# A change to a kernel

A Trainium2 kernel in raw Bass. Each change is traced through the code before it is run; then its result is given, and at the end why.

## The inputs

From the reference program:

~~~python
kernel_name = 'mk_lm_tower_d1_tok_ids256_r4_82b792'
~~~

The reference program's inputs, by name, type and shape:

~~~text
x: int32 [32, 512]
L0_tok_W: float32 [50257, 64]
L0_attn_qkv_weight: float32 [192, 64]
L0_attn_qkv_bias: float32 [192]
L0_attn_proj_weight: float32 [64, 64]
L0_attn_proj_bias: float32 [64]
L0_attn_bias_table: float32 [255, 8]
L0_ffn_W_gat: float32 [64, 16]
L0_ffn_att_src: float32 [4, 4]
L0_ffn_att_dst: float32 [4, 4]
L0_ffn_b_gat: float32 [16]
L0_ffn_ln_gamma: float32 [16]
L0_ffn_ln_beta: float32 [16]
L0_ffn_W1: float32 [4, 64, 128]
L0_ffn_b1: float32 [4, 128]
L0_ffn_W2: float32 [4, 128, 64]
L0_ffn_b2: float32 [4, 64]
L0_ffn_edge_index: int32 [2, 262144]
~~~

## The kernel

This version passes the check below. Parts that the changes do not touch are left out, as marked.

~~~python
import concourse.bass as bass
from concourse import mybir
from contextlib import ExitStack
import numpy as np
def lm_tower_kernel(nc, x, emb, qkv_w, proj_w, bias_rev, att, w_gat, gat_rows, w1, w2, b2_rows, edges, pos_enc, consts, out):
    f32, bf16, i32 = mybir.dt.float32, mybir.dt.bfloat16, mybir.dt.int32
    ALU, ACT, AX = mybir.AluOpType, mybir.ActivationFunctionType, mybir.AxisListType
    P = 128
    SEQS, SEQ = x.shape
    D = emb.shape[1]
    WIN = SEQ // P
    SHIFT = P // 2
    NH, HD = 8, 8
    NB = SEQS * WIN
    NE = edges.shape[1]
    NT = NE // P
    NX = 4
    HID = 2 * D
    CH = 4
    CE = CH * P
    NCH = NE // CE + NB
    LC = (NCH + 4) * CH
    NS = 8
    TW = NT // NB
    FW = 32
    BIG = float(2 ** 20)
    EMPTY = P << 14
    EPS = 1e-5
    ctx = ExitStack()
    with ctx:
        def sb(name, shape, dt=f32):
            return ctx.enter_context(nc.sbuf_tensor(name, shape, dt))
        def sem(name):
            return ctx.enter_context(nc.semaphore(name))
        edge_list = nc.dram_tensor("edge_list", [P * LC, 1], i32, kind="Internal").ap()
        node_rows = nc.dram_tensor("node_rows", [NB * P, FW], f32, kind="Internal").ap()
        expert_out = nc.dram_tensor("expert_out", [NB * P, NX * D], f32, kind="Internal").ap()
        h_sb = sb("h_sb", [P, NB, D])
        rows_sb = sb("rows_sb", [P, NB, FW])
        big_i = sb("big_i", [P, LC], i32)
        pay_i = sb("pay_i", [P, LC], i32)
        big_f = sb("big_f", [P, LC])
        iota_b = sb("iota_b", [P, P], bf16)
        cst = sb("cst", [P, 5 * P + LC // CH])
        ident, iota_f, upper, ones, flip = (cst[:, k * P:(k + 1) * P] for k in range(5))
# ... lines 46 to 81 left out
        block_of = sb("block_of", [P, LC // CH], i32)
# ... lines 83 to 98 left out
        hh = sb("hh", [HID, NX, SEQ])
        eo = sb("eo", [P, WIN, NX, D])
        gt = sb("gt", [P, WIN, 16])
        ab16 = sb("ab16", [P, WIN, NX], bf16)
        state = sb("state", [P, NB + 1, 12])
        acc = sb("acc", [P, NB + 1, NX, NX + 1])
        src_now = sb("src_now", [P, 4, CH], i32)
        nodes = sb("nodes", [P, 4, CH, FW])
        hot = sb("hot", [P, 2, CH, P])
        hotT = sb("hotT", [P, 2, CH, P])
        hotT_b = sb("hotT_b", [P, 2, CH, P], bf16)
        halves_b = sb("halves_b", [8, 2, CE], bf16)
        top = sb("top", [P, NX])
        dst_in = sb("dst_in", [P, 2, 8])
        fade = sb("fade", [P, 2, NX])
        lg = sb("lg", [P, 2, CH, NX])
        msg = sb("msg", [P, 2, CH, NX, NX + 1])
        ag = sb("ag", [P, NB, 16])
        ag2 = sb("ag2", [P, NB, 16])
        g1 = sb("g1", [P, NB])
        g2 = sb("g2", [P, NB])
        g3 = sb("g3", [P, NB])
        sc = sb("sc", [P, NB, NX])
        wins = sb("wins", [P, NB, NX])
        gate = sb("gate", [P, NB, NX])
        GB = 8
        eb = rows_sb[:, :, :].rearrange("p b f -> p (b f)").rearrange("p (k b e d) -> p k b e d", k=2, b=GB, e=NX)
        psum = [ctx.enter_context(nc.psum_tensor(f"bank{k}", [P, 512], f32)) for k in range(8)]
        count_ps = psum[0:2]
        bank_x, bank_y = psum[6], psum[7]
        names = """apart dve_late dve_chunk dve_end dve_mix const_loaded const_ready ids_loaded edges_loaded eo_free dve_step
            tok_T tok_ready tok_now_ready emb_gathered emb_used hist_oh hist_added hist_done base_mm base_row base_set
            chunk_cmp chunk_sum oh_ready ranked ranks_read counted addr_a addr_b scat_a scat_b edges_sorted
            var_ready log_ready rstd_ready xn_ready xT_mm xT_ready qk_mm v_mm kT_ready q_v_ready s_mm shifted probs pT_mm pT_ready o_mm o_ready oT_mm oT_ready
            proj_mm xn2_ready xT2_mm xT2_ready gat_mm rows_ready rows_out hid_mm hid_ready eo_mm eo_ready eo_out
            sorted_read list_loaded list_ready state_ready src_ready gath_0 gath_1 gath_2 gath_3 hot_ready hotT_mm halves_mm hotT_ready halves_ready
            top_mm top_read dst_ready edge_mm fade_in fade_ready lg_ready weights msg_ready sums_mm
            gvar_ready glog grstd gate_in gate_exp eb_a eb_b eb_used out_ready
            out_done""".split()
        NCH_IT = NCH // 4
        S = {n: sem(n) for n in names}
        class Steps:
            def __init__(self, eng, name, start, it, per):
                self.eng, self.sem, self.start, self.it, self.per, self.n = eng, S[name], start, it, per, 0
            def __call__(self, ins):
                self.n += 1
                ins.then_inc(self.sem, 1)
                base = self.start + self.n
                self.eng.wait_ge(self.sem, base if self.it is None else self.it * self.per + base)
        def apart(eng):
            eng.sem_inc(S["apart"], 1)
        def one(i):
            return bass.ds(i, 1)
        block = ctx.enter_context(nc.Block())
        HIST_IT = NT // 32
        consts_in = 13
        DVE_CH, DVE_MIX = 4 * 9, 2 * 4
        DVE_SEQ = 75
        @block.sync
        def _(sp):
            sp.dma_start(xi[:, :], x).then_inc(S["ids_loaded"], 16)
            sp.dma_start(big_i[:, 0:NT], edges[1:2, :].rearrange("a (p t) -> (a p) t", p=P)).then_inc(S["edges_loaded"], 16)
            sp.dma_start(pay_i[:, 0:NT], edges[0:1, :].rearrange("a (p t) -> (a p) t", p=P)).then_inc(S["edges_loaded"], 16)
            for dst, src in ((cst[:, :], consts[0:P, :]), (pe_sb[:, :, :], pos_enc.rearrange("(w p) d -> p w d", p=P)),
                             (qkvw_sb[:, :], qkv_w), (projw_sb[:, :], proj_w), (w1_sb[:, :, :], w1.rearrange("e k n -> k e n")),
                             (w2_sb[:, :, :], w2.rearrange("e k n -> k e n")), (wg_sb[:, :], w_gat),
                             (b2_sb[:, :, :].rearrange("p e d -> p (e d)"), b2_rows.to_broadcast([P, NX * D])),
                             (att_sb[:, :, :].rearrange("p a b -> p (a b)"), att.to_broadcast([P, 32])),
                             (gr_sb[:, :, :].rearrange("p a b -> p (a b)"), gat_rows.to_broadcast([P, 48])),
                             (hmask[:, :], consts[P:P + D, 0:NH])):
                sp.dma_start(dst, src).then_inc(S["const_loaded"], 16)
            for v in range(2):
                src = bass.AP(tensor=bias_rev.tensor, offset=bias_rev.offset, ap=[[1, P], [2 * P - 1, NH], [1, P]])
                sp.dma_start(rb_sb[:, v, :, :], src).then_inc(S["const_loaded"], 16)
            sp.sem_inc(S["eo_free"], 1)
            with sp.Fori(0, SEQS) as s:
                sp.wait_ge(S["rows_ready"], s + 1)
                sp.dma_start(node_rows.rearrange("(b p) f -> p b f", p=P)[:, bass.ds(s * WIN, WIN), :], rows_sb[:, bass.ds(s * WIN, WIN), :]).then_inc(S["rows_out"], 16)
                sp.wait_ge(S["eo_ready"], s + 1)
                sp.dma_start(expert_out.rearrange("(b p) f -> p b f", p=P)[:, bass.ds(s * WIN, WIN), :], eo[:, :, :, :].rearrange("p w e d -> p w (e d)")).then_inc(S["eo_out"], 16)
                sp.wait_ge(S["eo_out"], s * 16 + 16)
                sp.sem_inc(S["eo_free"], 1)
            sp.wait_ge(S["scat_a"], 16 * NS * (NB + 1))
            sp.wait_ge(S["scat_b"], 16 * NS * (NB + 1))
            sp.wait_ge(S["sorted_read"], 1)
            sp.dma_start(big_i[:, :], edge_list.rearrange("(p t) a -> p (t a)", p=P)).then_inc(S["list_loaded"], 16)
            sp.wait_ge(S["eo_out"], 16 * SEQS)
            with sp.Fori(0, NB // GB // 2) as i:
                for k, loaded in ((0, "eb_a"), (1, "eb_b")):
                    sp.wait_ge(S["eb_used"], i * 2 + k + 1)
                    sp.dma_start(eb[:, k, :, :, :].rearrange("p b e d -> p b (e d)"),
                                 expert_out.rearrange("(b p) f -> p b f", p=P)[:, bass.ds((i * 2 + k) * GB, GB), :]).then_inc(S[loaded], 16)
            sp.wait_ge(S["out_ready"], 1)
            for w in range(WIN - 1):
                sp.dma_start(out[:, w * P + SHIFT:(w + 1) * P + SHIFT, :].rearrange("s p d -> p s d"), h_sb[:, w:NB:WIN, :]).then_inc(S["out_done"], 16)
            sp.dma_start(out[:, SEQ - SHIFT:SEQ, :].rearrange("s p d -> p s d"), h_sb[0:SHIFT, WIN - 1:NB:WIN, :]).then_inc(S["out_done"], 16)
            sp.dma_start(out[:, 0:SHIFT, :].rearrange("s p d -> p s d"), h_sb[SHIFT:P, WIN - 1:NB:WIN, :]).then_inc(S["out_done"], 16)
            sp.wait_ge(S["out_done"], 16 * (WIN + 1))
        @block.gpsimd
        def _(gp):
            def gather_tokens(w):
                gp.indirect_dma_start(emb_now[:, w, :], None, emb, bass.IndirectOffsetOnAxis(ap=tok_now[:, w:w + 1], axis=0)).then_inc(S["emb_gathered"], 16)
            gp.wait_ge(S["const_ready"], 1)
            for k, scattered in ((0, "scat_a"), (1, "scat_b")):
                gp.dma_start(edge_list.rearrange("(p t) a -> p (t a)", p=P)[:, k * LC // 2:(k + 1) * LC // 2],
                             rows_sb[:, :, :].rearrange("p a b -> p (a b)")[:, 0:LC // 2].bitcast(i32)).then_inc(S[scattered], 16 * NS)
            gp.wait_ge(S["scat_a"], 16 * NS)
            gp.wait_ge(S["scat_b"], 16 * NS)
            with gp.Fori(0, SEQS) as s:
                gp.wait_ge(S["tok_now_ready"], s + 1)
                apart(gp)
                for w in range(WIN):
                    gather_tokens(w)
                for w in range(WIN):
                    for b, ready, scattered in ((0, "addr_a", "scat_a"), (1, "addr_b", "scat_b")):
                        gp.wait_ge(S[ready], s * WIN + w + 1)
                        apart(gp)
                        for j in range(NS):
                            gp.indirect_dma_start(edge_list, bass.IndirectOffsetOnAxis(ap=addr_i[:, b, j:j + 1], axis=0), pay_now[:, b, j:j + 1], None).then_inc(S[scattered], 16)
            def gather_nodes(k):
                for j in range(CH):
                    gp.indirect_dma_start(nodes[:, k, j, :], None, node_rows, bass.IndirectOffsetOnAxis(ap=src_now[:, k, j:j + 1], axis=0)).then_inc(S[f"gath_{k}"], 16)
            gp.wait_ge(S["rows_out"], 16 * SEQS)
            with gp.Fori(0, NCH_IT) as i:
                for k in range(4):
                    gp.wait_ge(S["src_ready"], i * 4 + k + 1)
                    gp.wait_ge(S["sums_mm"], i * 4 + k + 1)
                    apart(gp)
                    gather_nodes(k)
            gp.wait_ge(S["src_ready"], NCH + 1)
            gp.wait_ge(S["sums_mm"], NCH + 1)
            gather_nodes(0)
        @block.vector
        def _(dve):
            v = nc.vector
            do = Steps(dve, "dve_step", 0, None, 0)
            dve.wait_ge(S["ids_loaded"], 16)
            do(v.tensor_copy(xf[:, 0:SEQ - SHIFT], xi[:, SHIFT:SEQ]))
            v.tensor_copy(xf[:, SEQ - SHIFT:SEQ], xi[:, 0:SHIFT]).then_inc(S["tok_T"], 1)
            dve.wait_ge(S["const_loaded"], 16 * consts_in)
            v.tensor_copy(iota_b[:, :], iota_f)
            v.tensor_copy(before_b[:, :], upper)
# ... lines 241 to 250 left out
            for h in range(NX):
                v.tensor_tensor(sel_b[:, h, :], ident[0:8, h:h + 1].to_broadcast([8, P]), ident[0:8, h + NX:h + NX + 1].to_broadcast([8, P]), ALU.add)
            v.memset(rows_sb[:, :, :].rearrange("p a b -> p (a b)")[:, 0:LC].bitcast(i32), EMPTY).then_inc(S["const_ready"], 1)
            dve.wait_ge(S["const_ready"], 1)
            dve.wait_ge(S["edges_loaded"], 32)
            tmp_i = h_sb[:, 0:NT // D, :].rearrange("p a b -> p (a b)").bitcast(i32)
            for ids in (big_i[:, 0:NT], pay_i[:, 0:NT]):
# ... lines 258 to 299 left out
            with dve.Fori(0, SEQS) as s:
                do = Steps(dve, "dve_step", pre, s, DVE_SEQ)
                v.tensor_copy(tok_now[:, :].rearrange("p (w a) -> p w a", a=1), tok_i[:, :, one(s)]).then_inc(S["tok_now_ready"], 1)
                def norm(src, dst, k):
                    apart(dve)
                    do(v.bn_stats(stat[:, :], src))
                    apart(dve)
                    do(v.bn_aggr(mv[:, :], stat[:, :]))
                    v.tensor_scalar(rstd[:, :], mv[:, 1:2], EPS, None, ALU.add).then_inc(S["var_ready"], 1)
                    dve.wait_ge(S["rstd_ready"], s * (2 * WIN) + k)
                    return v.tensor_scalar(dst, src, mv[:, 0:1], rstd[:, 0:1], ALU.subtract, ALU.mult)
                def onehots(w, g):
                    dve.wait_ge(S["counted"], s * 16 + w * 4 + g + 1)
                    for j in range(CH):
                        last = v.tensor_scalar(oh[:, g % 2, j, :], iota_b[:, :], big_f[:, one(s * 64 + w * 16 + g * 4 + j)], None, ALU.is_equal)
                    last.then_inc(S["oh_ready"], 1)
# ... lines 316 to 377 left out
                do(v.tensor_copy(rows[:, :, 20:24], ab16[:, :, :]))
                v.tensor_tensor(rows[:, :, 24:28], rows[:, :, 16:20], rows[:, :, 20:24], ALU.subtract).then_inc(S["rows_ready"], 1)
                dve.wait_ge(S["eo_mm"], s + 1)
                dve.wait_ge(S["eo_free"], s + 1)
                for e in range(NX):
                    src = (bank_x, bank_y)[e // 2][:, (e % 2) * 256:(e % 2) * 256 + 256].rearrange("p (w d) -> p w d", w=WIN)
# ... lines 384 to 386 left out
            do = Steps(dve, "dve_late", 0, None, 0)
# ... lines 388 to 393 left out
            v.memset(acc[:, 0:NB, :, 0:1], 1.0)
            v.tensor_copy(acc[:, 0:NB, :, 1:NX + 1], rows_sb[:, :, 0:16].rearrange("p b (h k) -> p b h k", h=NX)).then_inc(S["state_ready"], 1)
            dve.wait_ge(S["state_ready"], 1)
            dve.sem_inc(S["sorted_read"], 1)
            dve.wait_ge(S["list_loaded"], 16)
            do(v.tensor_single_scalar(pay_i[:, :], big_i[:, :], 14, ALU.logical_shift_right))
            do(v.tensor_copy(big_f[:, :], pay_i[:, :]))
            v.tensor_single_scalar(big_i[:, :], big_i[:, :], (1 << 14) - 1, ALU.bitwise_and).then_inc(S["list_ready"], 1)
            def hots(c, k):
                for j in range(CH):
                    last = v.tensor_scalar(hot[:, k % 2, j, :], iota_f, big_f[:, one(c * CH + j)], None, ALU.is_equal)
                last.then_inc(S["hot_ready"], 1)
            hots(0, 0)
            with dve.Fori(0, NCH_IT) as i:
                do = Steps(dve, "dve_chunk", 0, i, DVE_CH)
                for k in range(4):
                    c = i * 4 + k
                    s2 = k % 2
                    b = dve.value_load(block_of[0:1, one(c)], min_val=0, max_val=NB)
                    st = state[:, one(b), :].rearrange("p a f -> p (a f)")
                    hots(c + 1, k + 1)
                    v.tensor_copy(dst_in[:, s2, 0:4], st[:, 8:12])
                    dve.wait_ge(S["top_mm"], c + 1)
                    for q in range(4):
                        last = v.tensor_reduce(top[:, q:q + 1], psum[2 + q][:, :], AX.X, ALU.max)
                    last.then_inc(S["top_read"], 1)
                    dve.wait_ge(S["top_read"], c + 1)
                    do(v.scalar_tensor_tensor(st[:, 0:4], top[:, :], -BIG, st[:, 0:4], ALU.add, ALU.max))
                    do(v.tensor_tensor(lg[:, s2, 0, :], st[:, 0:4], st[:, 8:12], ALU.add))
                    do(v.scalar_tensor_tensor(dst_in[:, s2, 4:8], lg[:, s2, 0, :], 0.2, lg[:, s2, 0, :], ALU.mult, ALU.max))
                    dve.sem_inc(S["dst_ready"], 1)
                    v.tensor_tensor(fade[:, s2, :], st[:, 4:8], dst_in[:, s2, 4:8], ALU.subtract).then_inc(S["fade_in"], 1)
                    dve.wait_ge(S["fade_in"], c + 1)
                    do(v.tensor_scalar(st[:, 4:8], dst_in[:, s2, 4:8], 1.0, None, ALU.mult))
                    dve.wait_ge(S["edge_mm"], c + 1)
                    dst_ps = psum[6][:, 0:32].rearrange("p (j f) -> p j f", j=CH)
                    do(v.tensor_tensor(lg[:, s2, :, :], nodes[:, k, :, 16:20], dst_ps[:, :, 0:4], ALU.add))
                    do(v.scalar_tensor_tensor(lg[:, s2, :, :], lg[:, s2, :, :], 0.2, lg[:, s2, :, :], ALU.mult, ALU.max))
                    do(v.tensor_tensor(lg[:, s2, :, :], lg[:, s2, :, :], dst_ps[:, :, 4:8], ALU.subtract))
                    v.tensor_scalar(lg[:, s2, :, :], lg[:, s2, :, :], 20.0, None, ALU.min).then_inc(S["lg_ready"], 1)
                    dve.wait_ge(S["weights"], c + 1)
                    for h in range(NX):
                        last = v.tensor_tensor(msg[:, s2, :, h, 1:NX + 1], nodes[:, k, :, 4 * h:4 * h + 4], msg[:, s2, :, h, 0:1].to_broadcast([P, CH, NX]), ALU.mult)
                    last.then_inc(S["msg_ready"], 1)
                    ac = acc[:, one(b), :, :].rearrange("p a h f -> p (a h) f")
                    dve.wait_ge(S["fade_ready"], c + 1)
                    do(v.tensor_tensor(ac, ac, fade[:, s2, :].rearrange("p (h a) -> p h a", a=1).to_broadcast([P, NX, NX + 1]), ALU.mult))
                    dve.wait_ge(S["sums_mm"], c + 5)
                    do(v.tensor_tensor(ac, ac, psum[7][:, 0:20].rearrange("p (h f) -> p h f", h=NX), ALU.add))
                assert do.n == DVE_CH, do.n
            do = Steps(dve, "dve_end", 0, None, 0)
            def wide(ap):
                return ap.rearrange("p (b a) -> p b a", a=1)
            dve.sem_inc(S["eb_used"], 2)
            w4 = acc[:, 0:NB, :, 0:1].rearrange("p b h a -> p b (h a)")
            do(v.tensor_scalar(sc[:, :, :], w4, 1e-16, None, ALU.add))
# ... lines 450 to 458 left out
            do(v.tensor_reduce(g1[:, :], ag2[:, :, :], AX.X, ALU.add))
            v.tensor_scalar(g1[:, :], g1[:, :], 1.0 / 16, EPS, ALU.mult, ALU.add).then_inc(S["gvar_ready"], 1)
            dve.wait_ge(S["grstd"], 1)
            do(v.tensor_tensor(ag[:, :, :], ag[:, :, :], wide(g1[:, :]).to_broadcast([P, NB, 16]), ALU.mult))
# ... lines 463 to 487 left out
                do = Steps(dve, "dve_mix", 0, i, DVE_MIX)
# ... lines 489 to 501 left out
        def _(act):
            a = nc.scalar
            with act.Fori(0, SEQS) as s:
                def root(k):
                    act.wait_ge(S["var_ready"], s * (2 * WIN) + k)
                    a.activation(rstd[:, :], rstd[:, :], ACT.Ln).then_inc(S["log_ready"], 1)
                    act.wait_ge(S["log_ready"], s * (2 * WIN) + k)
                    a.activation(rstd[:, :], rstd[:, :], ACT.Exp, scale=-0.5).then_inc(S["rstd_ready"], 1)
                for w in range(WIN):
                    n = s * WIN + w
                    root(2 * w + 1)
                    act.wait_ge(S["xT_mm"], n + 1)
                    a.activation(xT[0:D, :], bank_x[0:D, 0:P], ACT.Copy).then_inc(S["xT_ready"], 1)
                    act.wait_ge(S["qk_mm"], n + 1)
                    a.activation(kT[:, :], bank_y[0:D, P:2 * P], ACT.Copy).then_inc(S["kT_ready"], 1)
                    act.wait_ge(S["shifted"], n + 1)
                    a.activation(pr[:, :, :], pr[:, :, :], ACT.Exp).then_inc(S["probs"], 1)
                    act.wait_ge(S["pT_mm"], n + 1)
                    for k in range(2):
                        last = a.activation(prT[:, 4 * k:4 * k + 4, :], psum[4 + k][:, :].rearrange("p (h k) -> p h k", h=4), ACT.Copy)
                    last.then_inc(S["pT_ready"], 1)
                    act.wait_ge(S["oT_mm"], n + 1)
                    a.activation(oT[0:D, :], bank_x[0:D, 192:192 + P], ACT.Copy).then_inc(S["oT_ready"], 1)
                    root(2 * w + 2)
                    act.wait_ge(S["xT2_mm"], n + 1)
                    a.activation(xT2[0:D, w, :], bank_x[0:D, 320:320 + P], ACT.Copy).then_inc(S["xT2_ready"], 1)
                act.wait_ge(S["hid_mm"], s + 1)
                for e in range(NX):
                    last = a.activation(hh[:, e, :], psum[2 + e][:, :], ACT.Gelu)
                last.then_inc(S["hid_ready"], 1)
            def sources(c, k):
                a.activation(src_now[:, k % 4, :], big_i[:, bass.ds(c * CH, CH)], ACT.Copy).then_inc(S["src_ready"], 1)
            def turned(c, k):
                act.wait_ge(S["hotT_mm"], c + 1)
                a.activation(hotT[:, k % 2, :, :], psum[0][:, :], ACT.Copy)
                a.activation(hotT_b[:, k % 2, :, :], psum[0][:, :], ACT.Copy).then_inc(S["hotT_ready"], 1)
                act.wait_ge(S["halves_mm"], c + 1)
                a.activation(halves_b[:, k % 2, :], psum[1][0:8, :], ACT.Copy).then_inc(S["halves_ready"], 1)
            act.wait_ge(S["list_ready"], 1)
            for k in range(3):
                sources(k, k)
            turned(0, 0)
            with act.Fori(0, NCH_IT) as i:
                for k in range(4):
                    c = i * 4 + k
                    sources(c + 3, k + 3)
                    turned(c + 1, k + 1)
                    act.wait_ge(S["fade_in"], c + 1)
                    a.activation(fade[:, k % 2, :], fade[:, k % 2, :], ACT.Exp).then_inc(S["fade_ready"], 1)
                    act.wait_ge(S["lg_ready"], c + 1)
                    a.activation(msg[:, k % 2, :, :, 0:1].rearrange("p j h a -> p (j h) a"), lg[:, k % 2, :, :].rearrange("p j (h a) -> p (j h) a", a=1), ACT.Exp).then_inc(S["weights"], 1)
            act.wait_ge(S["gvar_ready"], 1)
            a.activation(g1[:, :], g1[:, :], ACT.Ln).then_inc(S["glog"], 1)
            act.wait_ge(S["glog"], 1)
            a.activation(g1[:, :], g1[:, :], ACT.Exp, scale=-0.5).then_inc(S["grstd"], 1)
            act.wait_ge(S["gate_in"], 1)
            a.activation(g2[:, :], g2[:, :], ACT.Exp).then_inc(S["gate_exp"], 1)
        @block.tensor
        def _(pe):
            t = nc.tensor
            pe.wait_ge(S["tok_T"], 1)
            pe.wait_ge(S["const_loaded"], 16 * consts_in)
            pe.wait_ge(S["const_ready"], 1)
            for w in range(WIN):
                last = t.transpose(bank_x[:, w * SEQS:(w + 1) * SEQS], xf[:, w * P:(w + 1) * P], ident[0:SEQS, 0:SEQS])
# ... lines 567 to 570 left out
            with pe.Fori(0, HIST_IT) as i:
                for g in range(8):
                    pe.wait_ge(S["hist_oh"], i * 8 + g + 1)
                    t.matmul(count_ps[g % 2][:, :], ones_b[:, :], oh[:, g % 2, :, :], start=False, stop=True, skip_group_check=True).then_inc(S["hist_added"], 1)
            t.transpose(bank_y[0:SEQS, 0:SEQS], xf[:, 0:SEQS], ident[0:SEQS, 0:SEQS]).then_inc(S["hist_done"], 1)
            pe.wait_ge(S["base_mm"], 1)
            t.matmul(bank_x[:, 0:P], rowb[:, :], upper, start=True, stop=True).then_inc(S["base_row"], 1)
            pe.wait_ge(S["chunk_cmp"], 1)
            t.matmul(bank_x[:, :], ones_b[:, :], cmp_b[:, 0:512], start=True, stop=True)
            t.matmul(bank_y[:, 0:LC // CH - 512], ones_b[:, :], cmp_b[:, 512:], start=True, stop=True).then_inc(S["chunk_sum"], 1)
            pe.wait_ge(S["base_set"], 1)
            for k in range(2):
                t.matmul(count_ps[k][:, :], ident, hist[:, 4 * k:4 * k + 4, :], start=True, stop=True, skip_group_check=True)
            pe.sem_inc(S["counted"], 2)
            with pe.Fori(0, SEQS) as s:
                def rank(w, g):
                    pe.wait_ge(S["oh_ready"], s * 16 + w * 4 + g + 1)
                    t.matmul(count_ps[g % 2][:, :], before_b[:, :], oh[:, g % 2, :, :], start=False, stop=True, skip_group_check=True).then_inc(S["ranked"], 1)
                def count(w, g):
                    pe.wait_ge(S["ranks_read"], s * 16 + w * 4 + g + 1)
                    t.matmul(count_ps[g % 2][:, :], notbefore_b[:, :], oh[:, g % 2, :, :], start=False, stop=True, skip_group_check=True).then_inc(S["counted"], 1)
                for w in range(WIN):
# ... lines 593 to 623 left out
                    apart(pe)
                    t.transpose(bank_x[0:D, 192:192 + P], on[:, :], ident).then_inc(S["oT_mm"], 1)
                    pe.wait_ge(S["oT_ready"], n + 1)
                    t.matmul(bank_y[:, 384:384 + D], oT[:, :], projw_sb[:, :], start=True, stop=True).then_inc(S["proj_mm"], 1)
                    count(w, 2)
                    pe.wait_ge(S["xn2_ready"], n + 1)
                    apart(pe)
                    t.transpose(bank_x[0:D, 320:320 + P], xn2[:, :], ident).then_inc(S["xT2_mm"], 1)
                    count(w, 3)
                pe.wait_ge(S["xT2_ready"], s * WIN + WIN)
# ... lines 634 to 643 left out
                        c = (e % 2) * 256 + w * D
                        last = t.matmul((bank_x, bank_y)[e // 2][:, c:c + D], hh[:, e, w * P:(w + 1) * P], w2_sb[:, e, :], start=True, stop=True)
                last.then_inc(S["eo_mm"], 1)
            def turn(c, k, gathers):
                pe.wait_ge(S["hot_ready"], c + 1)
                for j in range(CH):
                    last = t.transpose(psum[0][:, j * P:(j + 1) * P], hot[:, k % 2, j, :], ident)
                last.then_inc(S["hotT_mm"], 1)
                pe.wait_ge(S[f"gath_{k % 4}"], gathers * (16 * CH))
                for j in range(CH):
                    last = t.transpose(psum[1][0:8, j * P:(j + 1) * P], nodes[:, k % 4, j, 20:28], ident)
                last.then_inc(S["halves_mm"], 1)
            def tops(c, k):
                pe.wait_ge(S["hotT_ready"], c + 1)
                pe.wait_ge(S["halves_ready"], c + 1)
                for h in range(NX):
                    t.matmul(psum[2 + h][:, :], bigi_b[:, :], hotT_b[:, k % 2, :, :], start=True, stop=False)
                    last = t.matmul(psum[2 + h][:, :], sel_b[:, h, :], halves_b[:, k % 2, :], start=False, stop=True)
                last.then_inc(S["top_mm"], 1)
            pe.sem_inc(S["sums_mm"], 4)
            pe.wait_ge(S["state_ready"], 1)
            turn(0, 0, 1)
            tops(0, 0)
            with pe.Fori(0, NCH_IT) as i:
                for k in range(4):
                    c = i * 4 + k
                    turn(c + 1, k + 1, i + 1 + (k + 1) // 4)
                    pe.wait_ge(S["dst_ready"], c + 1)
                    for j in range(CH):
                        last = t.matmul(psum[6][:, j * 8:(j + 1) * 8], hotT[:, k % 2, j, :], dst_in[:, k % 2, :], start=True, stop=True)
                    last.then_inc(S["edge_mm"], 1)
                    tops(c + 1, k + 1)
                    pe.wait_ge(S["msg_ready"], c + 1)
                    for j in range(CH):
                        last = t.matmul(psum[7][:, 0:20], hot[:, k % 2, j, :], msg[:, k % 2, j, :, :], start=j == 0, stop=j == CH - 1)
                    last.then_inc(S["sums_mm"], 1)
def kernel(**inputs):
    import concourse.bacc as bacc
    from concourse.bass_utils import run_bass_kernel_spmd as run
    f = {k: np.ascontiguousarray(a) for k, a in inputs.items()}
    seq, d, p = 512, 64, 128
    lc = 4 * (262144 // 512 + 128 + 4)
    pos = np.arange(seq, dtype=np.float32)[:, None]
    k = np.arange(d)
    inv = np.power(np.float32(10000.0), -((k - k % 2).astype(np.float32) / np.float32(d))).astype(np.float32)
    angle = pos * inv
    pos_enc = np.roll(np.where(k % 2 == 0, np.sin(angle), np.cos(angle)).astype(np.float32), -p // 2, axis=0)
    top = np.concatenate([np.eye(p), np.tile(np.arange(p), (p, 1)), np.triu(np.ones((p, p)), 1), np.ones((p, p)), np.eye(p)[::-1],
                          np.tile(np.arange(lc // 4), (p, 1))], axis=1)
    mask = np.zeros((d, top.shape[1]))
    mask[np.arange(d), np.arange(d) // 8] = 8 ** -0.5
    consts = np.concatenate([top, mask]).astype(np.float32)
    arrays = {
        "x": f["x"], "emb": f["L0_tok_W"],
        "qkv_w": np.concatenate([f["L0_attn_qkv_weight"].T, f["L0_attn_qkv_bias"][None]]),
        "proj_w": np.concatenate([f["L0_attn_proj_weight"].T, f["L0_attn_proj_bias"][None]]),
        "bias_rev": np.ascontiguousarray(f["L0_attn_bias_table"][::-1].T),
        "att": np.concatenate([f["L0_ffn_att_src"].reshape(1, 16), f["L0_ffn_att_dst"].reshape(1, 16)], axis=1),
        "w_gat": f["L0_ffn_W_gat"],
        "gat_rows": np.concatenate([f["L0_ffn_b_gat"], f["L0_ffn_ln_gamma"], f["L0_ffn_ln_beta"]])[None],
        "w1": np.concatenate([f["L0_ffn_W1"], f["L0_ffn_b1"][:, None]], axis=1),
        "w2": f["L0_ffn_W2"], "b2_rows": f["L0_ffn_b2"].reshape(1, 256), "edges": f["L0_ffn_edge_index"],
        "pos_enc": pos_enc, "consts": consts,
    }
    nc = bacc.Bacc("TRN2", target_bir_lowering=False, num_devices=1)
    args = [nc.dram_tensor("in_" + n, a.shape, mybir.dt.from_np(a.dtype), kind="ExternalInput").ap() for n, a in arrays.items()]
    out = nc.dram_tensor("out_0", (32, 512, 64), mybir.dt.float32, kind="ExternalOutput").ap()
    lm_tower_kernel(nc, *args, out)
    r = run(nc, [{"in_" + n: np.ascontiguousarray(a) for n, a in arrays.items()}], core_ids=[0])
    return r.results[0]["out_0"]
~~~

## The check

Each version is built for the chip and then run in the instruction-level simulator with its race detector on. The run must end, and the outputs must be finite and agree with the reference within bounds. A version can fail by a data race, a semaphore race, a deadlock, NaN or inf, wrong values, a read of memory that it has not written, or a refusal by the build. The simulator fills memory that was never written with NaN and refuses most reads of bytes that still belong to an earlier tile.

## Change 1, to the kernel above

~~~diff
--- before.py
+++ after.py
@@ -19,7 +19,7 @@
     CH = 4
     CE = CH * P
     NCH = NE // CE + NB
-    LC = (NCH + 4) * CH
+    LC = (NCH + 8) * CH
     NS = 8
     TW = NT // NB
     FW = 32
@@ -102,19 +102,21 @@
         ab16 = sb("ab16", [P, WIN, NX], bf16)
         state = sb("state", [P, NB + 1, 12])
         acc = sb("acc", [P, NB + 1, NX, NX + 1])
-        src_now = sb("src_now", [P, 4, CH], i32)
-        nodes = sb("nodes", [P, 4, CH, FW])
-        hot = sb("hot", [P, 2, CH, P])
+        SL = 8
+        src_now = sb("src_now", [P, SL, CH], i32)
+        nodes = sb("nodes", [P, SL, CH, FW])
+        hot = sb("hot", [P, SL, CH, P])
         hotT = sb("hotT", [P, 2, CH, P])
         hotT_b = sb("hotT_b", [P, 2, CH, P], bf16)
         halves_b = sb("halves_b", [8, 2, CE], bf16)
         top = sb("top", [P, NX])
         dst_in = sb("dst_in", [P, 2, 8])
-        fade = sb("fade", [P, 2, NX])
+        score = sb("score", [P, 2, NX])
+        dst_e = sb("dst_e", [P, 2, CH, 8])
+        fade = sb("fade", [P, 4, NX])
         lg = sb("lg", [P, 2, CH, NX])
-        msg = sb("msg", [P, 2, CH, NX, NX + 1])
-        ag = sb("ag", [P, NB, 16])
-        ag2 = sb("ag2", [P, NB, 16])
+        msg = sb("msg", [P, 4, CH, NX, NX + 1])
+        ag, ag2 = (hot[:, k * SL // 2:(k + 1) * SL // 2, :, :].rearrange("p s j e -> p (s j e)").rearrange("p (b f) -> p b f", f=16) for k in range(2))
         g1 = sb("g1", [P, NB])
         g2 = sb("g2", [P, NB])
         g3 = sb("g3", [P, NB])
@@ -123,19 +125,30 @@
         gate = sb("gate", [P, NB, NX])
         GB = 8
         eb = rows_sb[:, :, :].rearrange("p b f -> p (b f)").rearrange("p (k b e d) -> p k b e d", k=2, b=GB, e=NX)
-        psum = [ctx.enter_context(nc.psum_tensor(f"bank{k}", [P, 512], f32)) for k in range(8)]
+        def pb(name, banks):
+            return ctx.enter_context(nc.psum_tensor(name, [P, banks * 512], f32))
+        four = pb("four", 4)
+        psum = [pb("bank0", 1), pb("bank1", 1)] + [four[:, k * 512:(k + 1) * 512] for k in range(4)] + [pb("bank6", 1), pb("bank7", 1)]
         count_ps = psum[0:2]
         bank_x, bank_y = psum[6], psum[7]
-        names = """apart dve_late dve_chunk dve_end dve_mix const_loaded const_ready ids_loaded edges_loaded eo_free dve_step
+        names = """apart dve_late dve_end dve_mix const_loaded const_ready ids_loaded edges_loaded eo_free dve_step
             tok_T tok_ready tok_now_ready emb_gathered emb_used hist_oh hist_added hist_done base_mm base_row base_set
             chunk_cmp chunk_sum oh_ready ranked ranks_read counted addr_a addr_b scat_a scat_b edges_sorted
             var_ready log_ready rstd_ready xn_ready xT_mm xT_ready qk_mm v_mm kT_ready q_v_ready s_mm shifted probs pT_mm pT_ready o_mm o_ready oT_mm oT_ready
             proj_mm xn2_ready xT2_mm xT2_ready gat_mm rows_ready rows_out hid_mm hid_ready eo_mm eo_ready eo_out
-            sorted_read list_loaded list_ready state_ready src_ready gath_0 gath_1 gath_2 gath_3 hot_ready hotT_mm halves_mm hotT_ready halves_ready
-            top_mm top_read dst_ready edge_mm fade_in fade_ready lg_ready weights msg_ready sums_mm
+            sorted_read list_loaded list_ready state_ready src_ready hot_ready hotT_mm halves_mm hotT_ready halves_ready
+            top_kept score_ready shift_kept lg_1 lg_2 lg_3 faded sums_kept top_mm top_read dst_ready edge_mm edge_out fade_in fade_ready lg_ready weights msg_ready sums_mm
             gvar_ready glog grstd gate_in gate_exp eb_a eb_b eb_used out_ready
             out_done""".split()
-        NCH_IT = NCH // 4
+        gathered = [sem(f"gathered_{k}") for k in range(SL)]
+        def chunks(eng, step):
+            for c in range(SL):
+                step(c, c, True, 0)
+            with eng.Fori(1, NCH // SL) as i:
+                for k in range(SL):
+                    step(i * SL + k, k, False, i)
+            for c in range(NCH, NCH + 3):
+                step(c, c % SL, True, c // SL)
         S = {n: sem(n) for n in names}
         class Steps:
             def __init__(self, eng, name, start, it, per):
@@ -152,7 +165,7 @@
         block = ctx.enter_context(nc.Block())
         HIST_IT = NT // 32
         consts_in = 13
-        DVE_CH, DVE_MIX = 4 * 9, 2 * 4
+        DVE_MIX = 2 * 4
         DVE_SEQ = 75
         @block.sync
         def _(sp):
@@ -215,19 +228,17 @@
                         apart(gp)
                         for j in range(NS):
                             gp.indirect_dma_start(edge_list, bass.IndirectOffsetOnAxis(ap=addr_i[:, b, j:j + 1], axis=0), pay_now[:, b, j:j + 1], None).then_inc(S[scattered], 16)
-            def gather_nodes(k):
+            def gather_nodes(c, k, first, lap):
+                if first and not 0 <= c < NCH + 2:
+                    return
+                gp.wait_ge(S["src_ready"], c + 1)
+                if not (first and c < SL):
+                    gp.wait_ge(S["sums_mm"], c + 1 - SL)
+                apart(gp)
                 for j in range(CH):
-                    gp.indirect_dma_start(nodes[:, k, j, :], None, node_rows, bass.IndirectOffsetOnAxis(ap=src_now[:, k, j:j + 1], axis=0)).then_inc(S[f"gath_{k}"], 16)
+                    gp.indirect_dma_start(nodes[:, k, j, :], None, node_rows, bass.IndirectOffsetOnAxis(ap=src_now[:, k, j:j + 1], axis=0)).then_inc(gathered[k], 16)
             gp.wait_ge(S["rows_out"], 16 * SEQS)
-            with gp.Fori(0, NCH_IT) as i:
-                for k in range(4):
-                    gp.wait_ge(S["src_ready"], i * 4 + k + 1)
-                    gp.wait_ge(S["sums_mm"], i * 4 + k + 1)
-                    apart(gp)
-                    gather_nodes(k)
-            gp.wait_ge(S["src_ready"], NCH + 1)
-            gp.wait_ge(S["sums_mm"], NCH + 1)
-            gather_nodes(0)
+            chunks(gp, gather_nodes)
         @block.vector
         def _(dve):
             v = nc.vector
@@ -401,46 +412,72 @@
             v.tensor_single_scalar(big_i[:, :], big_i[:, :], (1 << 14) - 1, ALU.bitwise_and).then_inc(S["list_ready"], 1)
             def hots(c, k):
                 for j in range(CH):
-                    last = v.tensor_scalar(hot[:, k % 2, j, :], iota_f, big_f[:, one(c * CH + j)], None, ALU.is_equal)
+                    last = v.tensor_scalar(hot[:, k % SL, j, :], iota_f, big_f[:, one(c * CH + j)], None, ALU.is_equal)
                 last.then_inc(S["hot_ready"], 1)
-            hots(0, 0)
-            with dve.Fori(0, NCH_IT) as i:
-                do = Steps(dve, "dve_chunk", 0, i, DVE_CH)
-                for k in range(4):
-                    c = i * 4 + k
-                    s2 = k % 2
-                    b = dve.value_load(block_of[0:1, one(c)], min_val=0, max_val=NB)
+            def block_number(c):
+                return dve.value_load(block_of[0:1, one(c)], min_val=0, max_val=NB)
+            numbers = {}
+            def chunk(c, k, first, lap):
+                lead, logits, weigh, close = (not first or c - back in range(NCH) for back in range(4))
+                e2, w2 = (k - 1) % 2, k % 2
+                if k == 0:
+                    numbers.clear()
+                if lead:
+                    b = numbers[k] = block_number(c)
                     st = state[:, one(b), :].rearrange("p a f -> p (a f)")
-                    hots(c + 1, k + 1)
-                    v.tensor_copy(dst_in[:, s2, 0:4], st[:, 8:12])
+                    hots(c + 2, k + 2)
+                    v.tensor_copy(dst_in[:, w2, 0:4], st[:, 8:12])
                     dve.wait_ge(S["top_mm"], c + 1)
-                    for q in range(4):
-                        last = v.tensor_reduce(top[:, q:q + 1], psum[2 + q][:, :], AX.X, ALU.max)
-                    last.then_inc(S["top_read"], 1)
+                    v.tensor_reduce(top[:, :], four[:, :].rearrange("p (h e) -> p h e", h=NX), AX.X, ALU.max).then_inc(S["top_read"], 1)
                     dve.wait_ge(S["top_read"], c + 1)
-                    do(v.scalar_tensor_tensor(st[:, 0:4], top[:, :], -BIG, st[:, 0:4], ALU.add, ALU.max))
-                    do(v.tensor_tensor(lg[:, s2, 0, :], st[:, 0:4], st[:, 8:12], ALU.add))
-                    do(v.scalar_tensor_tensor(dst_in[:, s2, 4:8], lg[:, s2, 0, :], 0.2, lg[:, s2, 0, :], ALU.mult, ALU.max))
-                    dve.sem_inc(S["dst_ready"], 1)
-                    v.tensor_tensor(fade[:, s2, :], st[:, 4:8], dst_in[:, s2, 4:8], ALU.subtract).then_inc(S["fade_in"], 1)
+                    v.scalar_tensor_tensor(st[:, 0:4], top[:, :], -BIG, st[:, 0:4], ALU.add, ALU.max).then_inc(S["top_kept"], 1)
+                le = lg[:, e2, :, :]
+                if logits:
+                    dve.wait_ge(S["edge_out"], c)
+                    v.tensor_tensor(le, nodes[:, (k - 1) % SL, :, 16:20], dst_e[:, e2, :, 0:4], ALU.add).then_inc(S["lg_1"], 1)
+                if lead:
+                    dve.wait_ge(S["top_kept"], c + 1)
+                    v.tensor_tensor(score[:, w2, :], st[:, 0:4], st[:, 8:12], ALU.add).then_inc(S["score_ready"], 1)
+                if logits:
+                    dve.wait_ge(S["lg_1"], c)
+                    v.scalar_tensor_tensor(le, le, 0.2, le, ALU.mult, ALU.max).then_inc(S["lg_2"], 1)
+                if lead:
+                    dve.wait_ge(S["score_ready"], c + 1)
+                    v.scalar_tensor_tensor(dst_in[:, w2, 4:8], score[:, w2, :], 0.2, score[:, w2, :], ALU.mult, ALU.max).then_inc(S["dst_ready"], 1)
+                if logits:
+                    dve.wait_ge(S["lg_2"], c)
+                    v.tensor_tensor(le, le, dst_e[:, e2, :, 4:8], ALU.subtract).then_inc(S["lg_3"], 1)
+                if lead:
+                    dve.wait_ge(S["dst_ready"], c + 1)
+                    v.tensor_tensor(fade[:, k % 4, :], st[:, 4:8], dst_in[:, w2, 4:8], ALU.subtract).then_inc(S["fade_in"], 1)
+                if logits:
+                    dve.wait_ge(S["lg_3"], c)
+                    v.tensor_scalar(le, le, 20.0, None, ALU.min).then_inc(S["lg_ready"], 1)
+                if lead:
                     dve.wait_ge(S["fade_in"], c + 1)
-                    do(v.tensor_scalar(st[:, 4:8], dst_in[:, s2, 4:8], 1.0, None, ALU.mult))
-                    dve.wait_ge(S["edge_mm"], c + 1)
-                    dst_ps = psum[6][:, 0:32].rearrange("p (j f) -> p j f", j=CH)
-                    do(v.tensor_tensor(lg[:, s2, :, :], nodes[:, k, :, 16:20], dst_ps[:, :, 0:4], ALU.add))
-                    do(v.scalar_tensor_tensor(lg[:, s2, :, :], lg[:, s2, :, :], 0.2, lg[:, s2, :, :], ALU.mult, ALU.max))
-                    do(v.tensor_tensor(lg[:, s2, :, :], lg[:, s2, :, :], dst_ps[:, :, 4:8], ALU.subtract))
-                    v.tensor_scalar(lg[:, s2, :, :], lg[:, s2, :, :], 20.0, None, ALU.min).then_inc(S["lg_ready"], 1)
-                    dve.wait_ge(S["weights"], c + 1)
-                    for h in range(NX):
-                        last = v.tensor_tensor(msg[:, s2, :, h, 1:NX + 1], nodes[:, k, :, 4 * h:4 * h + 4], msg[:, s2, :, h, 0:1].to_broadcast([P, CH, NX]), ALU.mult)
-                    last.then_inc(S["msg_ready"], 1)
-                    ac = acc[:, one(b), :, :].rearrange("p a h f -> p (a h) f")
-                    dve.wait_ge(S["fade_ready"], c + 1)
-                    do(v.tensor_tensor(ac, ac, fade[:, s2, :].rearrange("p (h a) -> p h a", a=1).to_broadcast([P, NX, NX + 1]), ALU.mult))
-                    dve.wait_ge(S["sums_mm"], c + 5)
-                    do(v.tensor_tensor(ac, ac, psum[7][:, 0:20].rearrange("p (h f) -> p h f", h=NX), ALU.add))
-                assert do.n == DVE_CH, do.n
+                    v.tensor_scalar(st[:, 4:8], dst_in[:, w2, 4:8], 1.0, None, ALU.mult).then_inc(S["shift_kept"], 1)
+                if close:
+                    bc = numbers[k - 3] if k >= 3 and k - 3 in numbers else block_number(c - 3)
+                    ac = acc[:, one(bc), :, :].rearrange("p a h f -> p (a h) f")
+                    if not first or c > 3:
+                        dve.wait_ge(S["sums_kept"], c - 3)
+                    dve.wait_ge(S["fade_ready"], c - 2)
+                    v.tensor_tensor(ac, ac, fade[:, (k - 3) % 4, :].rearrange("p (h a) -> p h a", a=1).to_broadcast([P, NX, NX + 1]), ALU.mult).then_inc(S["faded"], 1)
+                    dve.wait_ge(S["sums_mm"], c - 2)
+                if weigh:
+                    m = msg[:, (k - 2) % 4, :, :, :]
+                    dve.wait_ge(S["weights"], c - 1)
+                    v.tensor_tensor(m[:, :, :, 1:NX + 1], nodes[:, (k - 2) % SL, :, 0:16].rearrange("p j (h f) -> p j h f", h=NX), m[:, :, :, 0:1].to_broadcast([P, CH, NX, NX]),
+                                    ALU.mult).then_inc(S["msg_ready"], 1)
+                if close:
+                    dve.wait_ge(S["faded"], c - 2)
+                    v.tensor_tensor(ac, ac, psum[7][:, 0:20].rearrange("p (h f) -> p h f", h=NX), ALU.add).then_inc(S["sums_kept"], 1)
+                if lead:
+                    dve.wait_ge(S["shift_kept"], c + 1)
+            for k in range(2):
+                hots(k, k)
+            chunks(dve, chunk)
+            dve.wait_ge(S["sums_kept"], NCH)
             do = Steps(dve, "dve_end", 0, None, 0)
             def wide(ap):
                 return ap.rearrange("p (b a) -> p b a", a=1)
@@ -529,27 +566,35 @@
                 for e in range(NX):
                     last = a.activation(hh[:, e, :], psum[2 + e][:, :], ACT.Gelu)
                 last.then_inc(S["hid_ready"], 1)
+            AHEAD = 6
             def sources(c, k):
-                a.activation(src_now[:, k % 4, :], big_i[:, bass.ds(c * CH, CH)], ACT.Copy).then_inc(S["src_ready"], 1)
+                apart(act)
+                a.activation(src_now[:, k % SL, :], big_i[:, bass.ds(c * CH, CH)], ACT.Copy).then_inc(S["src_ready"], 1)
             def turned(c, k):
                 act.wait_ge(S["hotT_mm"], c + 1)
                 a.activation(hotT[:, k % 2, :, :], psum[0][:, :], ACT.Copy)
                 a.activation(hotT_b[:, k % 2, :, :], psum[0][:, :], ACT.Copy).then_inc(S["hotT_ready"], 1)
                 act.wait_ge(S["halves_mm"], c + 1)
                 a.activation(halves_b[:, k % 2, :], psum[1][0:8, :], ACT.Copy).then_inc(S["halves_ready"], 1)
+            def chunk(c, k, first, lap):
+                lead, logits = (not first or c - back in range(NCH) for back in range(2))
+                if logits:
+                    act.wait_ge(S["lg_ready"], c)
+                    a.activation(msg[:, (k - 1) % 4, :, :, 0:1].rearrange("p j h a -> p (j h) a"), lg[:, (k - 1) % 2, :, :].rearrange("p j (h a) -> p (j h) a", a=1), ACT.Exp).then_inc(S["weights"], 1)
+                if lead:
+                    act.wait_ge(S["fade_in"], c + 1)
+                    a.activation(fade[:, k % 4, :], fade[:, k % 4, :], ACT.Exp).then_inc(S["fade_ready"], 1)
+                    act.wait_ge(S["edge_mm"], c + 1)
+                    a.activation(dst_e[:, k % 2, :, :], psum[6][:, 0:8 * CH].rearrange("p (j f) -> p j f", j=CH), ACT.Copy).then_inc(S["edge_out"], 1)
+                    turned(c + 2, k + 2)
+                    if not first or c + AHEAD < NCH + 2:
+                        sources(c + AHEAD, k + AHEAD)
             act.wait_ge(S["list_ready"], 1)
-            for k in range(3):
+            for k in range(AHEAD):
                 sources(k, k)
-            turned(0, 0)
-            with act.Fori(0, NCH_IT) as i:
-                for k in range(4):
-                    c = i * 4 + k
-                    sources(c + 3, k + 3)
-                    turned(c + 1, k + 1)
-                    act.wait_ge(S["fade_in"], c + 1)
-                    a.activation(fade[:, k % 2, :], fade[:, k % 2, :], ACT.Exp).then_inc(S["fade_ready"], 1)
-                    act.wait_ge(S["lg_ready"], c + 1)
-                    a.activation(msg[:, k % 2, :, :, 0:1].rearrange("p j h a -> p (j h) a"), lg[:, k % 2, :, :].rearrange("p j (h a) -> p (j h) a", a=1), ACT.Exp).then_inc(S["weights"], 1)
+            for k in range(2):
+                turned(k, k)
+            chunks(act, chunk)
             act.wait_ge(S["gvar_ready"], 1)
             a.activation(g1[:, :], g1[:, :], ACT.Ln).then_inc(S["glog"], 1)
             act.wait_ge(S["glog"], 1)
@@ -647,11 +692,11 @@
             def turn(c, k, gathers):
                 pe.wait_ge(S["hot_ready"], c + 1)
                 for j in range(CH):
-                    last = t.transpose(psum[0][:, j * P:(j + 1) * P], hot[:, k % 2, j, :], ident)
+                    last = t.transpose(psum[0][:, j * P:(j + 1) * P], hot[:, k % SL, j, :], ident)
                 last.then_inc(S["hotT_mm"], 1)
-                pe.wait_ge(S[f"gath_{k % 4}"], gathers * (16 * CH))
+                pe.wait_ge(gathered[k % SL], gathers * (16 * CH))
                 for j in range(CH):
-                    last = t.transpose(psum[1][0:8, j * P:(j + 1) * P], nodes[:, k % 4, j, 20:28], ident)
+                    last = t.transpose(psum[1][0:8, j * P:(j + 1) * P], nodes[:, k % SL, j, 20:28], ident)
                 last.then_inc(S["halves_mm"], 1)
             def tops(c, k):
                 pe.wait_ge(S["hotT_ready"], c + 1)
@@ -660,29 +705,34 @@
                     t.matmul(psum[2 + h][:, :], bigi_b[:, :], hotT_b[:, k % 2, :, :], start=True, stop=False)
                     last = t.matmul(psum[2 + h][:, :], sel_b[:, h, :], halves_b[:, k % 2, :], start=False, stop=True)
                 last.then_inc(S["top_mm"], 1)
-            pe.sem_inc(S["sums_mm"], 4)
-            pe.wait_ge(S["state_ready"], 1)
-            turn(0, 0, 1)
-            tops(0, 0)
-            with pe.Fori(0, NCH_IT) as i:
-                for k in range(4):
-                    c = i * 4 + k
-                    turn(c + 1, k + 1, i + 1 + (k + 1) // 4)
+            def chunk(c, k, first, lap):
+                lead, _, sums = (not first or c - back in range(NCH) for back in range(3))
+                if lead:
+                    pe.wait_ge(S["top_read"], c + 1)
+                    tops(c + 1, k + 1)
                     pe.wait_ge(S["dst_ready"], c + 1)
                     for j in range(CH):
                         last = t.matmul(psum[6][:, j * 8:(j + 1) * 8], hotT[:, k % 2, j, :], dst_in[:, k % 2, :], start=True, stop=True)
                     last.then_inc(S["edge_mm"], 1)
-                    tops(c + 1, k + 1)
-                    pe.wait_ge(S["msg_ready"], c + 1)
+                    turn(c + 2, k + 2, lap + 1 + (k + 2) // SL)
+                if sums:
+                    pe.wait_ge(S["msg_ready"], c - 1)
+                    if not first or c > 2:
+                        pe.wait_ge(S["sums_kept"], c - 2)
                     for j in range(CH):
-                        last = t.matmul(psum[7][:, 0:20], hot[:, k % 2, j, :], msg[:, k % 2, j, :, :], start=j == 0, stop=j == CH - 1)
+                        last = t.matmul(psum[7][:, 0:20], hot[:, (k - 2) % SL, j, :], msg[:, (k - 2) % 4, j, :, :], start=j == 0, stop=j == CH - 1)
                     last.then_inc(S["sums_mm"], 1)
+            pe.wait_ge(S["state_ready"], 1)
+            turn(0, 0, 1)
+            tops(0, 0)
+            turn(1, 1, 1)
+            chunks(pe, chunk)
 def kernel(**inputs):
     import concourse.bacc as bacc
     from concourse.bass_utils import run_bass_kernel_spmd as run
     f = {k: np.ascontiguousarray(a) for k, a in inputs.items()}
     seq, d, p = 512, 64, 128
-    lc = 4 * (262144 // 512 + 128 + 4)
+    lc = 4 * (262144 // 512 + 128 + 8)
     pos = np.arange(seq, dtype=np.float32)[:, None]
     k = np.arange(d)
     inv = np.power(np.float32(10000.0), -((k - k % 2).astype(np.float32) / np.float32(d))).astype(np.float32)
~~~

### Trace

1. Hunks in order.
- `LC = (NCH + 8) * CH`, with `lc` in the host code: widens `big_i`, `pay_i`, `big_f`, `cst`, `block_of` and `edge_list`.
- Buffers: `src_now`, `nodes` and `hot` get 8 slots; `fade` and `msg` get 4; `score` and `dst_e` are new; `ag` and `ag2` become views of `hot`.
- PSUM: `four` spans 4 banks and `psum[2..5]` are views of it.
- Semaphores: `dve_chunk` and `gath_*` go; `gathered[0..7]` and the per-step names come.
- `chunks` runs chunks 0..7 unrolled, a loop over i = 1..79, then 640..642.
- GpSimd gathers run up to 8 chunks ahead.
- Vector: logits lag by 1 chunk, weights by 2, accumulation by 3.
- Scalar: `dst_e` copy, `AHEAD = 6`, logits one chunk late.
- Tensor: `tops(c+1)` first, then edges, `turn(c+2)`, and the sums of c-2.

2. Sizes. NCH = 512+128 = 640, so LC = 648*4 = 2592, and the host has 4*(512+128+8) = 2592. The last index in the loop is `sources(645)`, columns 2580..2583, inside 2592. `hots(641)` ends at 2567. The fill uses `rows_sb` 0:2592 of 4096. The chunk matmul writes 648-512 = 136 columns of `bank_y`. Part of the sorting code is left out. SBUF: `hot` +12288 B, `nodes` +2048 B, removed `ag`/`ag2` -16384 B, small rest; there is a net saving.

3. PSUM. Is 4+1+1+1+1 legal? It is 8 banks. Each view is one 512-column bank, so every matmul still writes one bank. The reduction takes `[P, 4, 512]` to `top` `[P, 4]`; the Trainium skill's errata page says a single instruction may read several PSUM banks. Tensor rewrites these banks only after `pe.wait_ge(S["top_read"], c + 1)`.

4. Do the eight gather slots and counts fit? Gather c waits `sums_mm >= c-7`, so chunk c-8 has been summed, and that waited for its `msg_ready`, the last read of `nodes`. For c = 8 the wait is 1. `turn(8)` is called at c = 6 with lap 0: gathers = 0+1+8//8 = 2, and slot 0 has had chunks 0 and 8. At c = 639, lap 79, k 7: 79+1+1 = 81; slot 1 has had 1, 9, ..., 641, which is 81. Gathers 640 and 641 run in the tail, and 642 returns early. One slot never has two laps in flight, because Tensor waited for the first lap before the sums that admit the second. The count is clean.

5. Can `sources(c+6)` overwrite addresses still in use? Its slot belonged to gather c-2. Scalar has waited for `edge_mm >= c+1`; before that matmul Tensor ran `turn(c+1)` in chunk c-1, after every gather through c+1. Ordered.

6. `hot`: `hots(c+2)` overwrites chunk c-6. Vector's preceding chunk waited for `sums_mm >= c-3`, so chunks through c-4 are done. The end phase writes `ag` in `hot`: `turn(641)` precedes the sums of 638 and 639 in Tensor order, and Vector waits `sums_kept >= 640` first. 4*4*128 = 2048 = 128*16 fits each view.

7. Is the removed ordering around bank 6 replaced? Tensor in chunk c writes the edges without waiting on `edge_out`. Its `tops(c+1)` comes first and waits `hotT_ready >= c+2`, produced by `turned(c+1)` in Scalar chunk c-1, after the `dst_e` copy there. Scalar is strict FIFO. So the copy has read bank 6 before the overwrite. For c = 0 there is no earlier copy.

8. Banks 0 and 1: `turn(c+2)` follows that same `tops(c+1)`, whose waits cover both `hotT_ready` and `halves_ready` of c+1. `turned(c+2)` rewrites `hotT[c%2]` after `edge_mm >= c+1`, after the last reads by `tops(c)` and the edge matmul. In the prologue `tops(0)` sits between `turn(0)` and `turn(1)`.

9. Bank 7: at Tensor chunk c the sums are of c-2 and wait `sums_kept >= c-2`, meaning c-3 has been read. At c = 2 no wait is needed; at c = 3 it is 1. Vector chunk c waits `sums_mm >= c-2`, which is chunk c-3.

10. Small buffers, Vector chunk c. `dst_in[c%2]`: chunk c-2's reader is covered by `edge_out >= c-1`, waited for in chunk c-1. `fade[c%4]`: chunk c-4 was consumed with `faded >= c-3` waited for in chunk c-1. `lg[(c-1)%2]`: Scalar's read of chunk c-3 is covered by `weights >= c-2` in chunk c-1. `dst_e[c%2]`: Scalar first waits `lg_ready >= c` (at c = 0 there is no earlier reader), after Vector's use of c-2. `msg` slot of c-1 was last read for c-5; Vector waited `sums_mm >= c-3` in chunk c-1, ahead of the `lg_ready` Scalar waits for.

11. Same-engine reads after writes, with no explicit drain between, need a wait on Vector, by the skill's VectorE page. `top`→`top_read`; `st[0:4]`→`top_kept`; `score`→`score_ready`; `dst_in`→`dst_ready`; `le`→`lg_1`, `lg_2`, `lg_3`; `st[4:8]`→`shift_kept` at chunk end; `ac`→`faded` and then `sums_kept >= c-3` in the next chunk. Each has its own wait. Equal consecutive blocks are therefore safe.

12. Deadlock? Vector c needs `tops(c)` from Tensor c-1, which needs `turned(c)` from Scalar c-2 and `hots(c)` from Vector c-2. Vector's logits need Scalar c-1, whose inputs are Vector c-1 and Tensor c-1's edges. The close needs sums of c-3 from Tensor c-1, which waits `msg_ready >= c-2` and `sums_kept >= c-3`, both given in Vector c-1. Every dependency points to an earlier chunk or earlier point.

13. Tail. Vector 640 does logits of 639; 641 weighs 639; 642 closes 639 with `sums_mm >= 640`. Tensor 640 and 641 sum 638 and 639; at 642 `sums` is false. Scalar `turned(641)` needs `turn(641)`, done at Tensor 639. All counts meet.

14. Block numbers: at k = 0 `numbers` is cleared; k < 3 reloads c-3, k >= 3 uses `numbers[k-3]` of the same trip. The tail k = 0, 1, 2 reload 637..639. Right block each time.

15. The widened weighting op has shape `[P, 4, 4, 4]`: three free dimensions, within `tensor_tensor`'s 3-D patterns; columns 1..4 are written and column 0 is read, without overlap. Register pressure from more `value_load` calls is not stated by the skill.

16. Weighing: no printed access lacks an order and every counter closes. The riskiest new access is the bank-6 rewrite without its own wait; the `hotT_ready` wait in `tops(c+1)`, reached after the `dst_e` copy, closes it. Residual doubt lies in left-out users of the PSUM views and the list width. The forecast is a pass.

Verdict before the run: it passes the check (chance of passing: 82 in 100).

### Result

The version passed the check.

## Why change 1 passed

A near version failed with a data race:

~~~text
RaceCondition: Single-core race (core 0)
READ(acc) without proper synchronization with prior op WRITE(acc) which is DVE instruction #23799, but this READ is only synchronized with DVE instructions through #23797.
Prior Instruction I-3571 : DVE TensorTensor wait:S[faded]>=638 out=[dt.float32@acc_set:R[DVE_tmp_3565][[2580, 128], [1, 20]]] in=[dt.float32@acc_set:R[DVE_tmp_3565][[2580, 128], [1, 20]], dt.float32@bank7_set:[[512, 128], [1, 20]]] op=AluOpType.add  update:S[sums_kept]++1
[cut]
~~~

From that version to this one:

~~~diff
--- before.py
+++ after.py
@@ -460,4 +460,6 @@
                     bc = numbers[k - 3] if k >= 3 and k - 3 in numbers else block_number(c - 3)
                     ac = acc[:, one(bc), :, :].rearrange("p a h f -> p (a h) f")
+                    if not first or c > 3:
+                        dve.wait_ge(S["sums_kept"], c - 3)
                     dve.wait_ge(S["fade_ready"], c - 2)
                     v.tensor_tensor(ac, ac, fade[:, (k - 3) % 4, :].rearrange("p (h a) -> p h a", a=1).to_broadcast([P, NX, NX + 1]), ALU.mult).then_inc(S["faded"], 1)
~~~

The place most easily broken is the accumulator across consecutive closes. The add of one chunk writes `ac`, and the next chunk's fade multiply reads `acc`, possibly the same block. The line that orders them is `dve.wait_ge(S["sums_kept"], c - 3)`.

The near version lacks it. Its prior write waits `S[faded]>=638`, so c - 2 = 638 and c = 640, closing chunk 637. The unordered READ is likely the multiply at c = 641, which the message does not name. There `lead` and `logits` are both false, so only `fade_ready`, a Scalar signal, stands before it. The message's #23797 and #23799 match that: at c = 640 the multiply, `msg` product and add come in that order, and the wait on `faded` covers only the multiply.

In earlier chunks the gap is hidden. Waits such as `top_read`, or `lg_1` at c = 640, are met by Vector instructions issued after the add. At c = 642 the multiply is equally bare without the line (not run).

The deciding rule is that a Vector instruction reading what an earlier one wrote, with no explicit drain between them, needs a semaphore wait. The message enforces it, and the Trainium skill's VectorE page gives it for the chip where no other Vector instruction comes between the two.

The trace in hindsight. The forecast was right. Step 11 decided it: it pairs `ac` with `faded` and then with `sums_kept >= c-3` in the next chunk, which is exactly the line the near version lacks. It did not notice that the wait carries weight only in the tail, at c = 641 and 642. Slot counts recompute: 2 at `turn(8)`, 81 at `turn(641)`, last list column 2583 of 2592. The pass settles, for the simulator, step 16's doubts about left-out users of the PSUM views and the list width, and step 15's about registers.

To carry over. When a loop is software-pipelined on one engine, check each same-engine read after write in the drain iterations too, where the leading stages are switched off and their waits no longer cover the accumulator by accident.
